# Attention row-maximum path: one whole-row score buffer and one reduction per row tile

A Trainium2 kernel in raw Bass, reviewed for correctness before it was run.

## The reference

~~~python
import numpy as np
import jax
import jax.numpy as jnp
def _softmax(x, axis=-1):
    return jax.nn.softmax(x, axis=axis)
def _gelu(x):
    return jax.nn.gelu(x, approximate=True)
def _silu(x):
    return jax.nn.silu(x)
def _sigmoid(x):
    return jax.nn.sigmoid(x)
def _layernorm(x, axis=-1, eps=1e-05):
    m = jnp.mean(x, axis=axis, keepdims=True)
    v = jnp.var(x, axis=axis, keepdims=True)
    return (x - m) / jnp.sqrt(v + eps)
def _scatter_add(tgt, idx, src, axis=0):
    return tgt.at[idx].add(src)
def _segment_sum(src, seg, n):
    return jax.ops.segment_sum(src, seg, n)
kernel_name = 'mk_adj_preln_d1_adj_r2_5029d9'
def setup_inputs(seed: int=0):
    np.random.seed(seed)
    _w = jnp.asarray
    def _rec_inputs():
        import jax
        import jax.numpy as jnp
        _gk = jax.random.key(seed)
        x = -0.0005207 + 1.001 * jax.random.normal(jax.random.fold_in(_gk, 1), (2048, 256), jnp.float32)
        _w = (1.0 + jnp.arange(2048, dtype=jnp.float32)) ** (-0.5)
        _w = _w / _w.mean()
        _pij = jnp.clip(0.00390625 * _w[:, None] * _w[None, :], 0.0, 1.0)
        _a = jax.random.uniform(jax.random.fold_in(_gk, 2), (2048, 2048)) < _pij
        adj = _a.astype(jnp.int32)
        _nm = jnp.ones((2048,), dtype=bool)
        nodemask = jnp.where(_nm, 1.0, 0.0).astype(jnp.int32)
        return (x, adj, nodemask)
    x, adj, nodemask = _rec_inputs()
    def _L0_gnn_setup():
        import jax, jax.numpy as jnp
        import numpy as np
        D = 256
        H = 8
        HD = D // H
        EPS = 1e-05
        NEG = -1e+30
        def layer_norm(x, scale, bias):
            mu = jnp.mean(x, axis=-1, keepdims=True)
            var = jnp.mean(jnp.square(x - mu), axis=-1, keepdims=True)
            return (x - mu) * jax.lax.rsqrt(var + EPS) * scale + bias
        key = jax.random.key(seed)
        ks = jax.random.split(key, 16)
        S = T = 2048
        inp = {'h_source': jax.random.normal(ks[0], (S, D), jnp.float32), 'h_target': jax.random.normal(ks[1], (T, D), jnp.float32), 'edge_mask': jax.random.randint(ks[2], (T, S), 0, 2, jnp.int32), 'source_mask': jnp.ones((S,), jnp.int32), 'target_mask': jnp.ones((T,), jnp.int32), 'ln1_scale': jnp.ones((D,), jnp.float32), 'ln1_bias': jnp.zeros((D,), jnp.float32), 'Wq': jax.random.normal(ks[3], (D, D), jnp.float32) / np.sqrt(D), 'bq': jnp.zeros((D,), jnp.float32), 'Wk': jax.random.normal(ks[4], (D, D), jnp.float32) / np.sqrt(D), 'bk': jnp.zeros((D,), jnp.float32), 'Wv': jax.random.normal(ks[5], (D, D), jnp.float32) / np.sqrt(D), 'bv': jnp.zeros((D,), jnp.float32), 'Wo': jax.random.normal(ks[6], (D, D), jnp.float32) / np.sqrt(D), 'bo': jnp.zeros((D,), jnp.float32), 'ln2_scale': jnp.ones((D,), jnp.float32), 'ln2_bias': jnp.zeros((D,), jnp.float32), 'W1': jax.random.normal(ks[7], (D, 4 * D), jnp.float32) / np.sqrt(D), 'W2': jax.random.normal(ks[8], (4 * D, D), jnp.float32) / np.sqrt(4 * D)}
        return inp
    _L0_gnn_all = _L0_gnn_setup()
    _L0_gnn_in = {k: v for k, v in _L0_gnn_all.items() if k in ('h_target', 'ln1_scale', 'ln1_bias', 'Wq', 'bq', 'Wk', 'bk', 'Wv', 'bv', 'Wo', 'bo', 'ln2_scale', 'ln2_bias', 'W1', 'W2')}
    del _L0_gnn_all
    return {'x': x, 'adj': adj, 'nodemask': nodemask, 'L0_gnn_h_target': _L0_gnn_in['h_target'], 'L0_gnn_ln1_scale': _L0_gnn_in['ln1_scale'], 'L0_gnn_ln1_bias': _L0_gnn_in['ln1_bias'], 'L0_gnn_Wq': _L0_gnn_in['Wq'], 'L0_gnn_bq': _L0_gnn_in['bq'], 'L0_gnn_Wk': _L0_gnn_in['Wk'], 'L0_gnn_bk': _L0_gnn_in['bk'], 'L0_gnn_Wv': _L0_gnn_in['Wv'], 'L0_gnn_bv': _L0_gnn_in['bv'], 'L0_gnn_Wo': _L0_gnn_in['Wo'], 'L0_gnn_bo': _L0_gnn_in['bo'], 'L0_gnn_ln2_scale': _L0_gnn_in['ln2_scale'], 'L0_gnn_ln2_bias': _L0_gnn_in['ln2_bias'], 'L0_gnn_W1': _L0_gnn_in['W1'], 'L0_gnn_W2': _L0_gnn_in['W2']}
def reference(x, adj, nodemask, L0_gnn_h_target, L0_gnn_ln1_scale, L0_gnn_ln1_bias, L0_gnn_Wq, L0_gnn_bq, L0_gnn_Wk, L0_gnn_bk, L0_gnn_Wv, L0_gnn_bv, L0_gnn_Wo, L0_gnn_bo, L0_gnn_ln2_scale, L0_gnn_ln2_bias, L0_gnn_W1, L0_gnn_W2):
    import jax
    import jax.numpy as jnp
    def _L0_gnn_ref(h_source, h_target, edge_mask, source_mask, target_mask, ln1_scale, ln1_bias, Wq, bq, Wk, bk, Wv, bv, Wo, bo, ln2_scale, ln2_bias, W1, W2):
        import jax, jax.numpy as jnp
        import numpy as np
        D = 256
        H = 8
        HD = D // H
        EPS = 1e-05
        NEG = -1e+30
        def layer_norm(x, scale, bias):
            mu = jnp.mean(x, axis=-1, keepdims=True)
            var = jnp.mean(jnp.square(x - mu), axis=-1, keepdims=True)
            return (x - mu) * jax.lax.rsqrt(var + EPS) * scale + bias
        smask = (source_mask == 1)[:, None]
        tmask = (target_mask == 1)[:, None]
        hs = layer_norm(h_source, ln1_scale, ln1_bias)
        ht = layer_norm(h_target, ln1_scale, ln1_bias)
        hs = jnp.where(smask, hs, 0.0)
        ht = jnp.where(tmask, ht, 0.0)
        T, S = (ht.shape[0], hs.shape[0])
        q = (ht @ Wq + bq).reshape(T, H, HD) / jnp.sqrt(jnp.float32(HD))
        k = (hs @ Wk + bk).reshape(S, H, HD)
        v = (hs @ Wv + bv).reshape(S, H, HD)
        logits = jnp.einsum('thd,shd->hts', q, k)
        logits = jnp.where(edge_mask[None] != 0, logits, NEG)
        probs = jax.nn.softmax(logits, axis=-1)
        ctx = jnp.einsum('hts,shd->thd', probs, v).reshape(T, D)
        attn = ctx @ Wo + bo
        attn = jnp.where(tmask, attn, 0.0)
        ht = ht + attn
        ht = layer_norm(ht, ln2_scale, ln2_bias)
        ht = jnp.where(tmask, ht, 0.0)
        ff = jax.nn.gelu(ht @ W1) @ W2
        return ht + ff
    h = jnp.maximum(_layernorm(x, axis=-1), 0.0)
    x = x + _L0_gnn_ref(h, L0_gnn_h_target, adj, nodemask, nodemask, L0_gnn_ln1_scale, L0_gnn_ln1_bias, L0_gnn_Wq, L0_gnn_bq, L0_gnn_Wk, L0_gnn_bk, L0_gnn_Wv, L0_gnn_bv, L0_gnn_Wo, L0_gnn_bo, L0_gnn_ln2_scale, L0_gnn_ln2_bias, L0_gnn_W1, L0_gnn_W2)
    return x
_drawn_inputs = setup_inputs
def setup_inputs(seed=0):
    import zlib
    import numpy as np
    out = dict(_drawn_inputs(seed))
    spreads = {'L0_gnn_ln1_scale': (1.0, 0.2),
     'L0_gnn_ln1_bias': (0.0, 0.1),
     'L0_gnn_bq': (0.0, 0.415),
     'L0_gnn_bk': (0.0, 0.8),
     'L0_gnn_bv': (0.0, 0.1),
     'L0_gnn_bo': (0.0, 0.1),
     'L0_gnn_ln2_scale': (1.0, 0.2),
     'L0_gnn_ln2_bias': (0.0, 0.1)}
    factors = {}
    for name, (base, spread) in spreads.items():
        noise = np.random.default_rng([zlib.crc32(name.encode()), seed]).standard_normal(out[name].shape)
        drawn = base * np.exp(spread * noise) if base else spread * noise
        out[name] = jnp.asarray(drawn.astype(out[name].dtype))
    for name, factor in factors.items():
        out[name] = (out[name] * factor).astype(out[name].dtype)
    return out
~~~

## The kernel before

This version passed the check below.

Parts that the change does not touch are left out, as marked.

~~~python
from contextlib import ExitStack
import concourse.bass as bass
from concourse import mybir
F32 = mybir.dt.float32
F16 = mybir.dt.float16
BF16 = mybir.dt.bfloat16
I32 = mybir.dt.int32
ALU = mybir.AluOpType
ACT = mybir.ActivationFunctionType
P = 128
N = 2048
D = 256
H = 8
HD = D // H
F = 4 * D
NT = N // P
DC = D // P
FC = F // P
TB = 512
TT = TB // P
NTB = N // TB
UNITS = NTB * H
STEPS = NT
PAIRS = STEPS // 2
AHEAD = 3
SHIFT_ROW = 3 * HD
VW = 2 * HD + 1
VS = VW + 1
CTX_TB = TT * H * VW
BLK32 = TT * N // 2
NEG = -1e30
EPS = 1e-5
INV_SQRT_HD = float(HD) ** -0.5
SHIFT_MAX = 60000.0
NORM_AT = (NTB - 1) * BLK32 + CTX_TB + TT * D
CREDIT = 2
# ... lines 37 to 41 left out
def gnn_kernel(nc, x, adj, nodemask, h_target, ln1_scale, ln1_bias, Wq, bq, Wk, bk, Wv, bv, Wo, bo,
               ln2_scale, ln2_bias, W1, W2, out):
    with ExitStack() as top:
        def sb(stack, name, shape, dt):
            return stack.enter_context(nc.sbuf_tensor(name, shape, dt))
        def psum(stack, name, shape, dt=F32):
            return stack.enter_context(nc.psum_tensor(name, shape, dt))
        def sem(name):
            return top.enter_context(nc.semaphore(name))
# ... lines 51 to 74 left out
def prologue(nc, sb, psum, sem, g):
# ... lines 76 to 79 left out
    with ExitStack() as mem:
# ... lines 81 to 106 left out
        WEIGHTS = 9 * 16
# ... lines 108 to 126 left out
        with nc.Block() as block:
            @block.sync
            def _(sp):
                for rows, dst, here in ((x, src, src_in), (h_target, tgt, tgt_in)):
                    for c in range(NTB):
                        sp.dma_start(dst[:, c * TT:(c + 1) * TT, :],
                                     rows[c * TB:(c + 1) * TB, :].rearrange("(t p) d -> p t d", p=P)).then_inc(here[c], 16)
                for i, w in enumerate((g["Wk"], g["Wv"])):
                    sp.dma_start(wkv[:, :, i, :], w.rearrange("(c p) n -> p c n", p=P)).then_inc(wts_in, 16)
                sp.dma_start(wq[:, :, :], g["Wq"].rearrange("(c p) n -> p c n", p=P)).then_inc(wts_in, 16)
                for i, b in enumerate((g["bk"], g["bv"])):
                    sp.dma_start(bias_kv[:, i, :], bcast_rows(b)).then_inc(wts_in, 16)
                sp.dma_start(bias_q[:, :], bcast_rows(g["bq"])).then_inc(wts_in, 16)
                with nc.allow_non_contiguous_dma(reason="small vectors, one element per partition"):
                    sp.dma_start(ln1_g[:, :], g["ln1_scale"].rearrange("(c p) -> p c", p=P)).then_inc(wts_in, 16)
                    sp.dma_start(ln1_b[:, :], g["ln1_bias"].rearrange("(c p) -> p c", p=P)).then_inc(wts_in, 16)
                    sp.dma_start(node_i[:, :], nodemask.rearrange("(t p) -> p t", p=P)).then_inc(wts_in, 16)
                with sp.Fori(0, NT) as m:
                    for h in range(2):
                        sp.wait_ge(mask_done, 2 * m + h + 1)
                        sp.wait_ge(adj_here[h], 16 * m + 1)
                        sp.dma_start(adj_half(m, h), adj[bass.ds(m * P, P), h * N // 2:(h + 1) * N // 2]).then_inc(adj_here[h], 16)
            @block.gpsimd
            def _(pool):
# ... lines 151 to 181 left out
            def _(act):
# ... lines 183 to 185 left out
                with act.Fori(0, NTB) as i:
                    for t in range(TT):
                        nb = bass.ds(i * TT + t, 1)
                        nc.scalar.activation(src[:, nb, :], src[:, nb, :], ACT.Relu, bias=nshift[:, nb],
                                             scale=rstd[:, nb]).then_inc(relu_done, 1)
                act.wait_ge(var_ready, 2)
                nc.scalar.activation(rstd[:, :], tmp[:, 3, :], ACT.Sqrt).then_inc(std_ready, 1)
# ... lines 193 to 210 left out
                def degrees(m, h):
                    act.wait_ge(adj_here[h], 16 * (m + 1) + 1)
                    nc.scalar.activation(mask_half(m, h), adj_half(m, h), ACT.Square,
                                         accum_out=deg_half[:, bass.ds(m, 1), h]).then_inc(deg_ready, 1)
                def pair(i, kind, last=False):
                    for b in range(2):
                        if not last or b == 0:
# ... lines 218 to 231 left out
            def _(dve):
# ... lines 233 to 240 left out
                def spread(cols, done):
# ... lines 242 to 249 left out
                    link(nc.vector.scalar_tensor_tensor(out=t1, in0=t0, scalar=D / 4.0, in1=t1, op0=ALU.mult, op1=ALU.add))
                    nc.vector.tensor_scalar(t3, t1, 1.0 / D, EPS, ALU.mult, ALU.add).then_inc(var_ready, 1)
                def invert(cols, done):
                    dve.wait_ge(std_ready, done)
# ... lines 254 to 275 left out
                dve.wait_ge(wts_in, WEIGHTS)
                link(nc.vector.tensor_scalar(node_f[:, :], node_i[:, :], 1.0, None, ALU.is_equal))
                invert(both, 2)
                def project(n, b, kind):
                    dve.wait_ge(proj_ready, n + 1 + CREDIT)
                    dve.wait_ge(stack_ready, n + 1)
                    if kind == "source":
                        dve.wait_ge(v_lo, n + 1)
                        for k, done in enumerate((k_ready, kv_ready)):
                            nc.vector.scalar_tensor_tensor(
                                out=kvf[b][:, k, :], in0=proj[b][:, k, :], scalar=node_f[:, bass.ds(n, 1)],
                                in1=bias_kv[:, k, :], op0=ALU.mult, op1=ALU.add).then_inc(done, 1)
                        return
                    m = n - NT
                    dve.wait_ge(v_lo, NT + CREDIT)
                    nc.vector.scalar_tensor_tensor(out=kvf[b][:, 1, :], in0=proj[b][:, 0, :],
                                                   scalar=node_f[:, bass.ds(m, 1)], in1=bias_q[:, :],
                                                   op0=ALU.mult, op1=ALU.add).then_inc(kv_ready, 1)
                    dve.wait_ge(kv_ready, n + 1 + CREDIT)
                    dve.wait_ge(scale_ready, m + 1)
                    nc.vector.tensor_scalar(kvf[b][:, 0, :], kvf[b][:, 1, :], q_scale[:, bass.ds(m, 1)], None,
                                            ALU.mult).then_inc(k_ready, 1)
                def edge_scales(m):
                    nb = bass.ds(m, 1)
                    dve.wait_ge(deg_ready, 2 * m + 2)
                    nc.vector.tensor_tensor(deg[:, nb], deg_half[:, nb, 0], deg_half[:, nb, 1], ALU.add).then_inc(deg_sum, 1)
                    dve.wait_ge(deg_sum, m + 1)
                    nc.vector.tensor_scalar(q_scale[:, nb], deg[:, nb], 0.0, INV_SQRT_HD, ALU.is_gt, ALU.mult).then_inc(scale_ready, 1)
# ... lines 304 to 311 left out
                def k_place(n):
                    return kT[:, :, bass.ds(n * P, P)]
                def q_place(i, t):
                    return qT[:, bass.ds(i * H, H), t * P:(t + 1) * P]
                def tile(n, i, b, kind, ahead, before):
                    if ahead is not None:
                        normalize(n + 2, b, ahead)
                    if b == 0:
                        edge_scales(i)
                    project(n, b, kind)
                    if before is not None:
                        stack_out(n - 1, 1 - b, before)
                    make_mask(i, b)
# ... lines 325 to 328 left out
                for n in range(2):
                    normalize(n, n, src)
                tile(0, 0, 0, "source", src, None)
                tile(1, 0, 1, "source", src, k_place(0))
                with dve.Fori(1, NT // 2 - 1) as i:
                    source_pair(i, src)
                source_pair(NT // 2 - 1, tgt)
                def target_block(blk, first, ahead=TT):
                    for t in range(TT):
                        n = blk * TT + t + NT
                        tile(n, blk * (TT // 2) + t // 2 + NT // 2, t % 2, "target", tgt if t < ahead else None,
                             first if t == 0 else q_place(blk, t - 1))
                target_block(0, k_place(NT - 1))
                with dve.Fori(1, NTB - 1) as blk:
                    target_block(blk, q_place(blk - 1, TT - 1))
                target_block(NTB - 1, q_place(NTB - 2, TT - 1), TT - 2)
                stack_out(2 * NT - 1, 1, q_place(NTB - 1, TT - 1))
                dve.wait_ge(stT_done, 2 * NT + CREDIT)
            @block.tensor
            def _(pe):
                for s in (nT_ready, proj_ready, kv_ready, stack_ready, stT_ready, stT_done, v_lo, tp_ready):
                    pe.sem_inc(s, CREDIT)
                for s in adj_here:
                    pe.sem_inc(s, 1)
                pe.wait_ge(ident_made, 11)
                pe.wait_ge(wts_in, WEIGHTS)
                wkv_c = wkv[:, :, :, :].rearrange("p c k d -> p c (k d)")
                def turn(n, b):
                    pe.wait_ge(norm_done, n + 1)
                    pe.wait_ge(nT_ready, n + 1)
                    for c in range(DC):
                        last = nc.tensor.transpose(tpose[b][:, c, :], normed[b][:, c * P:(c + 1) * P], ident32[:, :])
                    last.then_inc(tp_ready, 1)
                def project(n, b, w, width):
                    pe.wait_ge(nT_ready, n + 1 + CREDIT)
                    pe.wait_ge(kv_ready, n + 1)
                    for c in range(DC):
                        last = nc.tensor.matmul(proj[b][:, 0:width, :].rearrange("p k d -> p (k d)"), nT[b][:, c, :],
                                                w[:, c, :], start=(c == 0), stop=(c == DC - 1))
                    last.then_inc(proj_ready, 1)
                def turn_stack(n, b):
                    pe.wait_ge(stack_ready, n + 1 + CREDIT)
                    pe.wait_ge(stT_done, n + 1)
                    for h in range(H):
                        last = nc.tensor.transpose(stackT[b][:, h, :], stack[b][:, h, :], ident16[:, :])
                    last.then_inc(stT_ready, 1)
                def step(n, b, w, width, first=False, ahead=True):
                    if ahead:
                        turn(n + 1, 1 - b)
                    project(n, b, w, width)
                    if not first:
                        turn_stack(n - 1, 1 - b)
                kv, q = (wkv_c, 2), (wq[:, :, :], 1)
                turn(0, 0)
                step(0, 0, *kv, first=True)
                step(1, 1, *kv)
                with pe.Fori(1, NT // 2) as i:
                    for b in range(2):
                        step(2 * i + b, b, *kv)
                with pe.Fori(NT // 2, NT - 1) as i:
                    for b in range(2):
                        step(2 * i + b, b, *q)
                for b in range(2):
                    step(2 * NT - 2 + b, b, *q, ahead=b == 0)
                turn_stack(2 * NT - 1, 1)
def attention(nc, sb, psum, sem, g):
    kT, qT, v_sb, mask_nat, mask_ctx = g["kT"], g["qT"], g["v_sb"], g["mask_nat"], g["mask_ctx"]
    ident16, identb = g["ident16"], g["identb"]
    SLOTS = 4
    MASK_UNITS = UNITS - H
    PER_UNIT = NT // H
    LEAD = 2
    VECTOR_LO = (0, 3, 5, 8, 11, 13)
    POOL_LO = tuple(m for m in range(STEPS) if m not in VECTOR_LO)
    with ExitStack() as mem:
        mask_T = sb(mem, "mask_T", [P, 2, NT, TB], BF16)
        prob = sb(mem, "prob", [P, SLOTS, TB], F32)
        prob_lo = sb(mem, "prob_lo", [P, SLOTS, TB], F16)
        masked = g["weights"][:, DC * D:DC * D + N // 2].bitcast(BF16).rearrange("p (i s) -> p i s", i=2)
        half_max = sb(mem, "half_max", [P, PAIRS], F32)
        row_max = sb(mem, "row_max", [P, TT], F32)
        shift = sb(mem, "shift", [P, TT, SHIFT_ROW + 1], F16)
        score = [psum(mem, f"score{i}", [P, TB]) for i in range(2)]
        early = [psum(mem, f"early{i}", [P, N // 2]) for i in range(2)]
        ctx = psum(mem, "ctx", [P, TT, VW])
        turned = psum(mem, "turned", [P, TB])
        turned_b = turned[:, :].bitcast(BF16)[:, 0:TB]
        first_b = [score[i][:, :].bitcast(BF16)[:, 0:TB] for i in range(2)]
        score_ready = sem("score_ready")
        exp_done = sem("exp_done")
        lo_vector, lo_pool = sem("lo_vector"), sem("lo_pool")
        ctx_done = sem("ctx_done")
        ctx_out = sem("ctx_out")
        early_ready = sem("early_ready")
        max_done = sem("max_done")
        small = sem("small")
        shift_zero, shift_ready = sem("shift_zero"), sem("shift_ready")
        row_ready, row_done = sem("row_ready"), sem("row_done")
        norm_step = sem("norm_step")
        next_in = sem("next_in")
        mT_ready, mT_done = sem("mT_ready"), sem("mT_done")
        def prob_hi(slot):
            return prob[:, slot, :].bitcast(BF16).rearrange("p (t two) -> p t two", two=2)[:, :, 1]
        def every_unit(eng, unit):
            with eng.Fori(0, MASK_UNITS) as u:
                unit(u, True, True, True)
            with eng.Fori(MASK_UNITS, UNITS - LEAD) as u:
                unit(u, False, True, True)
            unit(UNITS - 2, False, False, True)
            unit(UNITS - 1, False, False, False)
        with nc.Block() as block:
            @block.sync
            def _(sp):
                sp.dma_start(g["wo"][:, :, :], g["Wo"].rearrange("(c p) n -> p c n", p=P)).then_inc(next_in, 16)
                sp.wait_ge(max_done, UNITS * PAIRS + 2)
                for i, v in enumerate(("ln1_scale", "ln1_bias", "bo", "ln2_scale", "ln2_bias")):
                    sp.dma_start(g["vecs"][:, i, :], bcast_rows(g[v])).then_inc(next_in, 16)
                for k in range(NTB):
                    at = k * BLK32 + CTX_TB
                    sp.dma_start(mask_ctx[:, at:at + TT * D].rearrange("p (t d) -> p t d", d=D),
                                 g["h_target"][k * TB:(k + 1) * TB, :].rearrange("(t p) d -> p t d", p=P)).then_inc(next_in, 16)
                sp.wait_ge(next_in, (6 + NTB) * 16)
            @block.tensor
            def _(pe):
                pe.sem_inc(ctx_done, SLOTS)
                def scores(u, m, at=None):
                    n = u * STEPS + m
                    if m == 0:
                        pe.wait_ge(row_done, u + 1)
                    pe.wait_ge(exp_done, n + 1)
                    nc.tensor.matmul(score[m % 2][:, :], kT[:, bass.ds(u % H, 1), m * P:(m + 1) * P],
                                     qT[:, bass.ds(u, 1), :], start=True, stop=False)
                    nc.tensor.matmul(score[m % 2][:, :], identb[:, :], mask_T[:, bass.ds((u // H) % 2, 1), m, :],
                                     start=False, stop=True).then_inc(score_ready, 1)
                def early_scores(w, s):
                    k, half = s // 2, s % 2
                    if half == 0:
                        pe.wait_ge(max_done, w * PAIRS + k + 1)
                    last = nc.tensor.matmul(early[k % 2][:, half * TB:(half + 1) * TB],
                                            qT[:, bass.ds(w, 1), (s // 4) * P:(s // 4 + 1) * P],
                                            kT[:, bass.ds(w % H, 1), (s % 4) * TB:(s % 4 + 1) * TB], start=True, stop=True)
                    if half == 1:
                        last.then_inc(early_ready, 1)
                def shift_row(w, masks):
                    pe.wait_ge(shift_ready, w + 1)
                    pe.wait_ge(mT_done, masks + 1)
                    for t in range(TT):
                        last = nc.tensor.matmul(turned[0:SHIFT_ROW + 1, t * P:(t + 1) * P], shift[:, t, :], ident16[:, :],
                                                start=True, stop=True)
                    last.then_inc(row_ready, 1)
                def turn_mask(blk, st, bank):
                    for t in range(TT):
                        last = nc.tensor.transpose(
                            bank[:, t * P:(t + 1) * P],
                            mask_nat[:, bass.ds(blk * TT + t, 1), bass.ds(st * P, P)].rearrange("p t s -> p (t s)"),
                            identb[:, :])
                    last.then_inc(mT_ready, 1)
                def context(u, m):
                    if m == 0:
                        pe.wait_ge(ctx_out, u + 1)
                    if m in VECTOR_LO:
                        pe.wait_ge(lo_vector, u * len(VECTOR_LO) + VECTOR_LO.index(m) + 1)
                    else:
                        pe.wait_ge(lo_pool, u * len(POOL_LO) + POOL_LO.index(m) + 1)
                    for t in range(TT):
                        cols = slice(t * P, (t + 1) * P)
                        v_h = v_sb[:, m, bass.ds(u % H, 1), 0:VW]
                        nc.tensor.matmul(ctx[:, t, :], prob_hi(m % SLOTS)[:, cols], v_h, start=(m == 0 and t == 0),
                                         stop=False, skip_group_check=True)
                        last = nc.tensor.matmul(ctx[:, t, :], prob_lo[:, m % SLOTS, cols], v_h, start=False,
                                                stop=(m == STEPS - 1), skip_group_check=True)
                    last.then_inc(ctx_done, 1)
                for s in range(STEPS):
                    early_scores(0, s)
                    if s >= 2:
                        pe.wait_ge(mT_done, s)
                    turn_mask(0, s, first_b[s % 2])
                shift_row(0, NT)
                for s in range(STEPS):
                    early_scores(1, s)
                for m in range(AHEAD):
                    scores(0, m)
                def unit(u, mask, early_too, more):
                    turned_before = NT + PER_UNIT * u if mask else NT * NTB
                    for s in range(STEPS):
                        if s + AHEAD < STEPS:
                            scores(u, s + AHEAD)
                        elif more:
                            scores(u + 1, s + AHEAD - STEPS)
                        if early_too:
                            for q in ([0, 1] if s == 0 else [s + 1] if s + 1 < STEPS else []):
                                early_scores(u + LEAD, q)
                        context(u, s)
                        if s == 4 and more:
                            shift_row(u + 1, turned_before)
                        if mask and s in (7, 11):
                            k = (s - 7) // 4
                            pe.wait_ge(row_done, u + 2)
                            pe.wait_ge(mT_done, turned_before + k + 1)
                            turn_mask(u // H + 1, (u % H) * PER_UNIT + k, turned_b)
                every_unit(pe, unit)
            @block.scalar
            def _(act):
                def exponential(u, m):
                    n = u * STEPS + m
                    act.wait_ge(score_ready, n + 1)
                    act.wait_ge(ctx_done, n + 1)
                    nc.scalar.activation(prob[:, m % SLOTS, :], score[m % 2][:, :], ACT.Exp).then_inc(exp_done, 1)
                def mask_out(j, buf, st, bank):
                    act.wait_ge(mT_ready, j + 1)
                    nc.scalar.activation(mask_T[:, bass.ds(buf, 1), bass.ds(st, 1), :].rearrange("p b s t -> p (b s t)"),
                                         bank, ACT.Copy).then_inc(mT_done, 1)
                def row_out(w):
                    act.wait_ge(row_ready, w + 1)
                    nc.scalar.activation(qT[SHIFT_ROW:SHIFT_ROW + 1, bass.ds(w, 1), :].rearrange("p u t -> p (u t)"),
                                         turned[SHIFT_ROW:SHIFT_ROW + 1, :], ACT.Copy).then_inc(row_done, 1)
                def context_out(u):
                    act.wait_ge(ctx_done, (u + 1) * STEPS + SLOTS)
                    dst = mask_ctx[:, bass.ds((u // H) * BLK32, CTX_TB)].rearrange("p (t h w) -> p t h w", t=TT, h=H)
                    nc.scalar.activation(dst[:, :, bass.ds(u % H, 1), :].rearrange("p t h w -> p t (h w)"), ctx[:, :, :],
                                         ACT.Copy).then_inc(ctx_out, 1)
                act.sem_inc(exp_done, 2)
                act.sem_inc(ctx_out, 1)
                act.sem_inc(mT_done, 1)
                with act.Fori(0, NT // 2) as i:
                    for b in range(2):
# ... lines 555 to 558 left out
                def unit(u, mask, early_too, more):
                    for s in range(STEPS):
                        if s + AHEAD < STEPS:
                            exponential(u, s + AHEAD)
                        elif more:
                            exponential(u + 1, s + AHEAD - STEPS)
                        if s == 5 and more:
                            row_out(u + 1)
                        if mask and s in (8, 12):
                            k = (s - 8) // 4
                            mask_out(NT + PER_UNIT * u + k, (u // H + 1) % 2, (u % H) * PER_UNIT + k,
                                     turned_b)
                    context_out(u)
                every_unit(act, unit)
            def low_part(eng, u, m, done):
                eng.wait_ge(exp_done, u * STEPS + m + 3)
                eng.tensor_tensor(prob_lo[:, m % SLOTS, :], prob[:, m % SLOTS, :], prob_hi(m % SLOTS),
                                  ALU.subtract).then_inc(done, 1)
            @block.gpsimd
            def _(pool):
                FIRST = [m for m in POOL_LO if m < 4]
                for m in FIRST:
                    low_part(nc.gpsimd, 0, m, lo_pool)
                def unit(u, mask, early_too, more):
                    for m in POOL_LO:
                        if m not in FIRST:
                            low_part(nc.gpsimd, u, m, lo_pool)
                    if more:
                        for m in FIRST:
                            low_part(nc.gpsimd, u + 1, m, lo_pool)
                every_unit(pool, unit)
            @block.vector
            def _(dve):
                def maxima(w, k, blk):
                    dve.wait_ge(early_ready, w * PAIRS + k + 1)
                    dve.wait_ge(max_done, w * PAIRS + k + 1)
                    dve.nop(nofuse=True)
                    half = slice((k % 2) * (N // 2), (k % 2 + 1) * (N // 2))
                    nc.vector.tensor_tensor_reduce(out=masked[:, k % 2, :], in0=early[k % 2][:, :],
                                                   in1=mask_nat[:, blk * TT + k // 2, half], scale=1.0, scalar=-3.0e38,
                                                   op0=ALU.add, op1=ALU.max, accum_out=half_max[:, k:k + 1]).then_inc(max_done, 1)
                def negated(w):
                    dve.wait_ge(max_done, (w + 1) * PAIRS + 2)
                    pair = half_max[:, :].rearrange("p (t two) -> p t two", two=2)
                    nc.vector.tensor_tensor(row_max[:, :], pair[:, :, 0], pair[:, :, 1], ALU.max).then_inc(small, 1)
                    dve.wait_ge(small, w + 1)
                    if not (isinstance(w, int) and w == 0):
                        dve.wait_ge(row_ready, w)
                    nc.vector.tensor_scalar(shift[:, :, SHIFT_ROW], row_max[:, :], -1.0, -SHIFT_MAX, ALU.mult,
                                            ALU.max).then_inc(shift_ready, 1)
                dve.sem_inc(max_done, 2)
                nc.vector.memset(shift[:, :, :], 0.0).then_inc(shift_zero, 1)
                dve.wait_ge(shift_zero, 1)
                for w in range(LEAD):
                    for k in range(PAIRS):
                        maxima(w, k, 0)
                    negated(w)
                low_part(nc.vector, 0, 0, lo_vector)
                def normalize():
                    dve.wait_ge(ctx_out, (NTB - 1) * H + 1)
                    dve.wait_ge(max_done, UNITS * PAIRS + 2)
                    for k in range(NTB - 1):
                        raw = raw_context(mask_ctx, k)
                        nc.vector.reciprocal(g["rden"][:, k, :], raw[:, :, VW - 1]).then_inc(norm_step, 1)
                        yield
                        nc.vector.tensor_tensor(raw[:, :, 0:HD], raw[:, :, 0:HD], raw[:, :, HD:2 * HD], ALU.add).then_inc(norm_step, 1)
                        yield
                        dve.wait_ge(norm_step, 3 * k + 2)
                        nc.vector.tensor_tensor(normed_context(mask_ctx, k).rearrange("p t (h d) -> p (t h) d", h=H),
                                                raw[:, :, 0:HD], g["rden"][:, k, :].unsqueeze(2).to_broadcast([P, TT * H, HD]),
                                                ALU.mult).then_inc(norm_step, 1)
                        yield
                norms = normalize()
                def unit(u, blk, more):
                    for k in range(PAIRS):
                        if blk is not None:
                            maxima(u + LEAD, k, blk)
                        for m in (2 * k + 3, 2 * k + 4):
                            if m in VECTOR_LO:
                                low_part(nc.vector, u, m, lo_vector)
                            elif m == STEPS and more:
                                low_part(nc.vector, u + 1, 0, lo_vector)
                        if blk is None:
                            next(norms, None)
                    if blk is not None:
                        negated(u + LEAD)
                for blk in range(NTB):
                    with dve.Fori(max(blk * H - LEAD, 0), (blk + 1) * H - LEAD) as u:
                        unit(u, blk, True)
                unit(UNITS - 2, None, True)
                unit(UNITS - 1, None, False)
def epilogue(nc, sb, psum, sem, g):
    mask_ctx, node_f, rden, ident32 = g["mask_ctx"], g["node_f"], g["rden"], g["ident32"]
    ht_shift, ht_rstd = g["nshift"][:, NT:], g["rstd"][:, NT:]
    wo, vecs = g["wo"], g["vecs"]
    LN1_G, LN1_B, BO, LN2_G, LN2_B = range(5)
    with ExitStack() as mem:
        xin = sb(mem, "xin", [P, NT, D], F32)
        w1 = sb(mem, "w1", [P, DC, F], F32)
        w2 = sb(mem, "w2", [P, FC, D], F32)
        w1_hi, w1_lo = (sb(mem, f"w1_{p}", [P, DC, F], F16) for p in ("hi", "lo"))
        w2_hi, w2_lo = (sb(mem, f"w2_{p}", [P, FC, D], F16) for p in ("hi", "lo"))
        csum = sb(mem, "csum", [P, TT * H, HD], F32)
        cnorm = sb(mem, "cnorm", [P, TT, D], F32)
        cT = sb(mem, "cT", [P, DC, TB], F32)
        h2 = sb(mem, "h2", [P, TT, D], F32)
        h2_hi, h2_lo = (sb(mem, f"h2_{p}", [P, DC, TB], F16) for p in ("hi", "lo"))
        gelu = sb(mem, "gelu", [P, 2, TB], F32)
        g_hi, g_lo = (sb(mem, f"g_{p}", [P, 2, FC, TB], F16) for p in ("hi", "lo"))
        yout = [sb(mem, f"yout{i}", [P, D], F32) for i in range(2)]
        stats = sb(mem, "stats2", [P, NT, 6], F32)
        tmp = sb(mem, "tmp2", [P, 4, NT], F32)
        mean = sb(mem, "mean2", [P, NT], F32)
        rstd = sb(mem, "rstd2", [P, NT], F32)
        tp = [psum(mem, f"tp{c}", [P, TB]) for c in range(DC)]
        row = [psum(mem, f"row{i}", [P, D]) for i in range(2)]
        up = [psum(mem, f"up{i}", [P, TB]) for i in range(2)]
        w1_in, w2_in, x_in = sem("w1_in"), sem("w2_in"), sem("x_in")
        link_s, bias_ready = sem("link_s"), sem("bias_ready")
# ... lines 678 to 692 left out
        def scale_targets(eng, k):
            eng.wait_ge(centred, TT * (k + 1))
            eng.tensor_tensor(res(k), res(k), wide(LN1_G), ALU.mult).then_inc(scaled[k], 1)
            eng.wait_ge(scaled[k], 1)
            eng.tensor_tensor(res(k), res(k), wide(LN1_B), ALU.add).then_inc(ht_ready[k], 1)
        with nc.Block() as block:
            @block.sync
            def _(sp):
                sp.dma_start(w1[:, :, :], g["W1"].rearrange("(c p) n -> p c n", p=P)).then_inc(w1_in, 16)
                sp.dma_start(w2[:, :, :], g["W2"].rearrange("(c p) n -> p c n", p=P)).then_inc(w2_in, 16)
                sp.dma_start(xin[:, :, :], g["x"].rearrange("(t p) d -> p t d", p=P)).then_inc(x_in, 16)
                out_rows = g["out"].rearrange("(i two p) d -> p i two d", two=2, p=P)
                with sp.Fori(0, NT // 2) as i:
                    for b in range(2):
                        sp.wait_ge(y_out, 2 * i + b + 1 + CREDIT)
                        sp.dma_start(out_rows[:, bass.ds(i, 1), b, :], yout[b][:, :]).then_inc(stored[b], 16)
                for b in range(2):
                    sp.wait_ge(stored[b], (NT // 2) * 16)
            @block.gpsimd
            def _(pool):
                nc.gpsimd.tensor_tensor(vecs[:, LN1_B, :], vecs[:, LN1_B, :], vecs[:, BO, :], ALU.add).then_inc(bias_ready, 1)
                pool.wait_ge(bias_ready, 1)
                for k in range(1, NTB):
# ... lines 716 to 721 left out
                for k in range(NTB):
                    pool.wait_ge(h2_ready, k + 1)
                    nc.gpsimd.tensor_tensor(xin[:, bass.ds(k * TT, TT), :], xin[:, bass.ds(k * TT, TT), :], h2[:, :, :],
                                            ALU.add).then_inc(res_ready, 1)
            @block.scalar
            def _(act):
                def centre(k):
                    for t in range(TT):
                        nb = bass.ds(k * TT + t, 1)
                        r = mask_ctx[:, bass.ds(k * BLK32 + CTX_TB + t * D, D)]
                        nc.scalar.activation(r, r, ACT.Identity, bias=ht_shift[:, nb], scale=ht_rstd[:, nb]).then_inc(centred, 1)
                def context_T(k):
                    for c in range(DC):
# ... lines 735 to 738 left out
                def h2_high(k):
                    for c in range(DC):
                        act.wait_ge(tp_ready2, DC * (NTB + k) + c + 2)
                        if k > 0 and c == 0:
                            act.wait_ge(up_ready, FC * k)
                        nc.scalar.activation(h2_hi[:, c, :], tp[c][:, :], ACT.Copy).then_inc(h2_hi_ready, 1)
                def deviation(a, b, done):
                    act.wait_ge(var2, done)
                    cols = slice(a * TT, b * TT)
                    nc.scalar.activation(rstd[:, cols], tmp[:, 3, cols], ACT.Sqrt).then_inc(std2, 1)
                centre(0)
# ... lines 750 to 762 left out
                for k in range(NTB):
                    for f in range(FC):
# ... lines 765 to 769 left out
                        act.wait_ge(gelu_ready, j + 1 + CREDIT)
                        if k >= 2 and f == 0:
                            act.wait_ge(row_ready2, 1 + NT + TT * (k - 1))
                        nc.scalar.activation(g_hi[:, k % 2, f, :], gelu[:, f % 2, :], ACT.Copy).then_inc(g_hi_ready, 1)
# ... lines 774 to 776 left out
            def _(dve):
# ... lines 778 to 782 left out
                def add_rows(k):
                    dve.wait_ge(ht_ready[k], 1)
                    for t in range(TT):
                        n = k * TT + t
                        r = mask_ctx[:, bass.ds(k * BLK32 + CTX_TB + t * D, D)]
                        dve.wait_ge(row_ready2, n + 2)
                        nc.vector.tensor_tensor(r, row[t % 2][:, :], r, ALU.add).then_inc(row_read, 1)
                        dve.wait_ge(row_read, n + 1 + CREDIT)
                        nc.vector.bn_stats(stats[:, bass.ds(n, 1), :], r).then_inc(stat2, 1)
                def spread(a, b):
# ... lines 793 to 801 left out
                    link(nc.vector.scalar_tensor_tensor(out=t1, in0=t0, scalar=D / 4.0, in1=t1, op0=ALU.mult, op1=ALU.add))
                    nc.vector.tensor_scalar(t3, t1, 1.0 / D, EPS, ALU.mult, ALU.add).then_inc(var2, 1)
                def invert(a, b, done):
                    cols = slice(a * TT, b * TT)
# ... lines 806 to 835 left out
                def store_rows(k):
                    dve.wait_ge(res_ready, k + 1)
                    for t in range(TT):
# ... lines 839 to 841 left out
                        if i > 0:
                            dve.wait_ge(stored[b], 16 * i)
                        nc.vector.tensor_tensor(yout[b][:, :], row[b][:, :], xin[:, n, :], ALU.add).then_inc(y_out, 1)
                dve.wait_ge(bias_ready, 1)
                scale_targets(nc.vector, 0)
# ... lines 847 to 944 left out
_INS = ["x", "adj", "nodemask", "L0_gnn_h_target", "L0_gnn_ln1_scale", "L0_gnn_ln1_bias", "L0_gnn_Wq", "L0_gnn_bq",
        "L0_gnn_Wk", "L0_gnn_bk", "L0_gnn_Wv", "L0_gnn_bv", "L0_gnn_Wo", "L0_gnn_bo", "L0_gnn_ln2_scale",
        "L0_gnn_ln2_bias", "L0_gnn_W1", "L0_gnn_W2"]
def kernel(**inputs):
# ... lines 949 to 954 left out
    for name in _INS:
        a = np.ascontiguousarray(inputs[name])
        arrays[f"in_{name}"] = a
        args.append(nc.dram_tensor(f"in_{name}", a.shape, mb.dt.from_np(a.dtype), kind="ExternalInput").ap())
    out = nc.dram_tensor("out_y", (N, D), mb.dt.from_np(np.dtype("float32")), kind="ExternalOutput").ap()
# ... lines 960 to 963 left out
~~~

## The change

The change computes each row's softmax shift from a whole 2048-column score row instead of two halves. TensorE fills one four-bank PSUM tensor `early` with four matmuls. VectorE then does one `tensor_tensor_reduce` per row tile, straight into `row_max`. This halves the number of reductions and removes `half_max`, the combining `tensor_tensor` and the `small` semaphore. The `max_done` and `early_ready` counts are rescaled from eight per unit to four.

~~~diff
--- before.py
+++ after.py
@@ -403,14 +403,13 @@
     with ExitStack() as mem:
         mask_T = sb(mem, "mask_T", [P, 2, NT, TB], BF16)
         prob = sb(mem, "prob", [P, SLOTS, TB], F32)
         prob_lo = sb(mem, "prob_lo", [P, SLOTS, TB], F16)
-        masked = g["weights"][:, DC * D:DC * D + N // 2].bitcast(BF16).rearrange("p (i s) -> p i s", i=2)
-        half_max = sb(mem, "half_max", [P, PAIRS], F32)
+        masked = g["weights"][:, DC * D:DC * D + N // 2].bitcast(BF16)
         row_max = sb(mem, "row_max", [P, TT], F32)
         shift = sb(mem, "shift", [P, TT, SHIFT_ROW + 1], F16)
         score = [psum(mem, f"score{i}", [P, TB]) for i in range(2)]
-        early = [psum(mem, f"early{i}", [P, N // 2]) for i in range(2)]
+        early = psum(mem, "early", [P, N])
         ctx = psum(mem, "ctx", [P, TT, VW])
         turned = psum(mem, "turned", [P, TB])
         turned_b = turned[:, :].bitcast(BF16)[:, 0:TB]
         first_b = [score[i][:, :].bitcast(BF16)[:, 0:TB] for i in range(2)]
@@ -420,9 +419,8 @@
         ctx_done = sem("ctx_done")
         ctx_out = sem("ctx_out")
         early_ready = sem("early_ready")
         max_done = sem("max_done")
-        small = sem("small")
         shift_zero, shift_ready = sem("shift_zero"), sem("shift_ready")
         row_ready, row_done = sem("row_ready"), sem("row_done")
         norm_step = sem("norm_step")
         next_in = sem("next_in")
@@ -439,9 +437,9 @@
         with nc.Block() as block:
             @block.sync
             def _(sp):
                 sp.dma_start(g["wo"][:, :, :], g["Wo"].rearrange("(c p) n -> p c n", p=P)).then_inc(next_in, 16)
-                sp.wait_ge(max_done, UNITS * PAIRS + 2)
+                sp.wait_ge(max_done, UNITS * TT + 1)
                 for i, v in enumerate(("ln1_scale", "ln1_bias", "bo", "ln2_scale", "ln2_bias")):
                     sp.dma_start(g["vecs"][:, i, :], bcast_rows(g[v])).then_inc(next_in, 16)
                 for k in range(NTB):
                     at = k * BLK32 + CTX_TB
@@ -460,15 +458,15 @@
                                      qT[:, bass.ds(u, 1), :], start=True, stop=False)
                     nc.tensor.matmul(score[m % 2][:, :], identb[:, :], mask_T[:, bass.ds((u // H) % 2, 1), m, :],
                                      start=False, stop=True).then_inc(score_ready, 1)
                 def early_scores(w, s):
-                    k, half = s // 2, s % 2
-                    if half == 0:
-                        pe.wait_ge(max_done, w * PAIRS + k + 1)
-                    last = nc.tensor.matmul(early[k % 2][:, half * TB:(half + 1) * TB],
-                                            qT[:, bass.ds(w, 1), (s // 4) * P:(s // 4 + 1) * P],
-                                            kT[:, bass.ds(w % H, 1), (s % 4) * TB:(s % 4 + 1) * TB], start=True, stop=True)
-                    if half == 1:
+                    t, part = s // TT, s % TT
+                    if part == 0:
+                        pe.wait_ge(max_done, w * TT + t + 1)
+                    last = nc.tensor.matmul(early[:, part * TB:(part + 1) * TB],
+                                            qT[:, bass.ds(w, 1), t * P:(t + 1) * P],
+                                            kT[:, bass.ds(w % H, 1), part * TB:(part + 1) * TB], start=True, stop=True)
+                    if part == TT - 1:
                         last.then_inc(early_ready, 1)
                 def shift_row(w, masks):
                     pe.wait_ge(shift_ready, w + 1)
                     pe.wait_ge(mT_done, masks + 1)
@@ -515,10 +513,11 @@
                             scores(u, s + AHEAD)
                         elif more:
                             scores(u + 1, s + AHEAD - STEPS)
                         if early_too:
-                            for q in ([0, 1] if s == 0 else [s + 1] if s + 1 < STEPS else []):
-                                early_scores(u + LEAD, q)
+                            if s % TT == 0:
+                                for part in range(TT):
+                                    early_scores(u + LEAD, s + part)
                         context(u, s)
                         if s == 4 and more:
                             shift_row(u + 1, turned_before)
                         if mask and s in (7, 11):
@@ -588,36 +587,32 @@
                             low_part(nc.gpsimd, u + 1, m, lo_pool)
                 every_unit(pool, unit)
             @block.vector
             def _(dve):
-                def maxima(w, k, blk):
-                    dve.wait_ge(early_ready, w * PAIRS + k + 1)
-                    dve.wait_ge(max_done, w * PAIRS + k + 1)
+                def maxima(w, t, blk):
+                    dve.wait_ge(early_ready, w * TT + t + 1)
+                    dve.wait_ge(max_done, w * TT + t + 1)
                     dve.nop(nofuse=True)
-                    half = slice((k % 2) * (N // 2), (k % 2 + 1) * (N // 2))
-                    nc.vector.tensor_tensor_reduce(out=masked[:, k % 2, :], in0=early[k % 2][:, :],
-                                                   in1=mask_nat[:, blk * TT + k // 2, half], scale=1.0, scalar=-3.0e38,
-                                                   op0=ALU.add, op1=ALU.max, accum_out=half_max[:, k:k + 1]).then_inc(max_done, 1)
+                    nc.vector.tensor_tensor_reduce(out=masked[:, :], in0=early[:, :],
+                                                   in1=mask_nat[:, blk * TT + t, :], scale=1.0, scalar=-3.0e38,
+                                                   op0=ALU.add, op1=ALU.max, accum_out=row_max[:, t:t + 1]).then_inc(max_done, 1)
                 def negated(w):
-                    dve.wait_ge(max_done, (w + 1) * PAIRS + 2)
-                    pair = half_max[:, :].rearrange("p (t two) -> p t two", two=2)
-                    nc.vector.tensor_tensor(row_max[:, :], pair[:, :, 0], pair[:, :, 1], ALU.max).then_inc(small, 1)
-                    dve.wait_ge(small, w + 1)
+                    dve.wait_ge(max_done, (w + 1) * TT + 1)
                     if not (isinstance(w, int) and w == 0):
                         dve.wait_ge(row_ready, w)
                     nc.vector.tensor_scalar(shift[:, :, SHIFT_ROW], row_max[:, :], -1.0, -SHIFT_MAX, ALU.mult,
                                             ALU.max).then_inc(shift_ready, 1)
-                dve.sem_inc(max_done, 2)
+                dve.sem_inc(max_done, 1)
                 nc.vector.memset(shift[:, :, :], 0.0).then_inc(shift_zero, 1)
                 dve.wait_ge(shift_zero, 1)
                 for w in range(LEAD):
-                    for k in range(PAIRS):
-                        maxima(w, k, 0)
+                    for t in range(TT):
+                        maxima(w, t, 0)
                     negated(w)
                 low_part(nc.vector, 0, 0, lo_vector)
                 def normalize():
                     dve.wait_ge(ctx_out, (NTB - 1) * H + 1)
-                    dve.wait_ge(max_done, UNITS * PAIRS + 2)
+                    dve.wait_ge(max_done, UNITS * TT + 1)
                     for k in range(NTB - 1):
                         raw = raw_context(mask_ctx, k)
                         nc.vector.reciprocal(g["rden"][:, k, :], raw[:, :, VW - 1]).then_inc(norm_step, 1)
                         yield
@@ -630,10 +625,10 @@
                         yield
                 norms = normalize()
                 def unit(u, blk, more):
                     for k in range(PAIRS):
-                        if blk is not None:
-                            maxima(u + LEAD, k, blk)
+                        if blk is not None and k % 2 == 0:
+                            maxima(u + LEAD, k // 2, blk)
                         for m in (2 * k + 3, 2 * k + 4):
                             if m in VECTOR_LO:
                                 low_part(nc.vector, u, m, lo_vector)
                             elif m == STEPS and more:
~~~

## The check

The check is the build for the chip, then a run in the instruction-level simulator with its race detector on. The run must end, and the outputs must be finite and agree with the reference within bounds. The ways it can end:

A. it passes
B. a data race: two accesses to the same memory (SBUF, PSUM or DRAM) that nothing orders, a PSUM bank conflict among them
C. a semaphore race: a wait that different increments can meet, or an increment or clear that is not ordered with a wait and can change what the wait sees
D. deadlock or hang: instructions wait on each other for ever, whether the build finds the cycle, the simulator stops, or the run times out
E. NaN or inf turns up in an output or on the way
F. wrong values: finite, but they differ from the reference by more than the check allows
G. a read of memory that was never written or still holds another tile's data, or an access out of bounds
H. the build refuses the kernel: no space, an operand or instruction that the hardware rules do not allow, or a check of the builder such as low-precision accumulation
I. the chip stops the program with an error

## The review, before the run

**Space and shapes: safe.** `early` is 2048 fp32, or 8 KiB and four banks, the same total as the two old 4 KiB tensors. With two `score` banks, `ctx` and `turned`, PSUM still fills eight banks. Each matmul writes 512 columns, which is one bank. `masked` is 1024 fp32 words viewed as 2048 bf16, matching `early[:, :]` and `mask_nat[:, blk * TT + t, :]`.

**Counts: safe.** `max_done` starts at 1 and gains 4 × 32, ending at 129 = `UNITS * TT + 1`. Both final waits ask for exactly that. `negated(0)` asks for 5, which is the prime plus four. `early_ready` gains one per row tile and is awaited at `w * TT + t + 1`.

**`early` reuse: safe.** TensorE waits for `max_done >= w * TT + t + 1`, so every earlier reduction has finished before it overwrites the four banks. VectorE waits for `early_ready` before reading. No bank is shared in flight.

**`masked` write after write: safe.** The prime is now 1, so each reduction waits for the one before it.

**Deadlock: none found.** In unit u, TensorE issues row tile t at s = 4t, after context 4t-1. VectorE reaches that reduction at k = 2t, with low parts up to 4t+2 done. The latest scores those need are issued at s = 4t-1. TensorE at s = 4t waits for reduction t-1, whose scores were issued at s = 4t-4. The prelude interleaves correctly too, since VectorE's reductions there need nothing from the exponentials.

**`mask_nat` and the later DMAs: safe.** The DMAs into `mask_ctx` and `vecs` wait for all 128 reductions.

**Values: unchanged.** The maximum over 2048 equals the maximum of two halves. All four columns of `row_max` are written before they are read.

**`row_max`: least trust.** The reduction now writes `accum_out=row_max[:, t:t + 1]`, and `negated` reads the whole of `row_max` with `tensor_scalar(...).then_inc(shift_ready, 1)`. There is one copy. The next unit's reduction 0 must therefore follow that read.

- VectorE never waits on `shift_ready`. Its waits before the write are `early_ready` and `max_done`, and `max_done` counts only reductions, all of them issued before the read.
- Take `negated(1)` and then `maxima(2, 0)`. TensorE issues `early_scores(2, 0..3)` at s = 0 of unit 0 after `max_done >= 9`, which the eight reductions alone satisfy. `shift_row(1)`, which waits for `shift_ready >= 2`, comes only at s = 4, after `context(0, 4)`. Thus `early_ready >= 9` carries no knowledge of the read.
- The `low_part(nc.vector, 0, 0, ...)` between them waits for `exp_done >= 3`, which depends only on `shift_ready >= 1`.
- The same gap recurs in each later unit. Row tile 1 is also issued before `shift_row` at s = 4. In the prelude, `maxima(1, 0)` is covered, because `shift_row(0)` precedes `early_scores(1, 0)` on TensorE.

The old code closed this. `half_max` was read by the combining op and `wait_ge(small, w + 1)` followed at once. The next `row_max` write came after late score tiles issued behind `shift_row`.

Only program order on VectorE remains. The Trainium skill's VectorE page says the drain between VectorE ops does not make a same-engine read-after-write safe without a semaphore. It does not settle write-after-read, where in-order streaming probably keeps the values right. However, this kernel guards a same-engine write-after-write on `masked` with a wait on its own semaphore, which suggests the detector does not accept program order. If it accepts program order for a write after a read, the version passes.

Chances: A 36, B 54, C 3, D 3, E 0, F 1, G 1, H 2, I 0.

Forecast: B

## The result

The version failed with a data race.

~~~text
RaceCondition: Single-core race (core 0)
WRITE(row_max) without proper synchronization with prior op READ(row_max) which is DVE instruction #294, but this WRITE is only synchronized with DVE instructions through #293.
Prior Instruction I-3891 : DVE TensorScalarPtr wait:S[row_ready]>=1 out=[dt.float16@shift_set+96:[[388, 128], [97, 4]]] in=[dt.float32@row_max_set:[[4, 128], [1, 4]], -1, -60000] op0=AluOpType.mult reverse0=False op1=AluOpType.max reverse1=False apply_transpose=False is_tensor_scalar_addr=False is_scalar_tensor_tensor=False is_tensor_tensor_scan=False negate_second_output=False  update:S[shift_ready]++1
Current Instruction I-3908 : DVE TENSOR_TENSOR_REDUCE_ADD_MAX out=[dt.bfloat16@weights_set+1024:[[3584, 128], [1, 2048]], dt.float32@row_max_set:[[4, 128], [1, 1]]] in=[dt.float32@early_set:[[2048, 128], [1, 2048]], dt.bfloat16@mask_ctx_set+4352:[[37120, 128], [1, 2048]], -300000000000000000000000000000000000000, 1] isa_opcode=174 verify=True op_name=TENSOR_TENSOR_REDUCE_ADD_MAX rd1_en=True subdim=0 shape=CustomDveShape.TTSS imm2=0.0 row=1 perf_max=0 stateful=False 
~~~

## The repair

A later version passed the same check. Against the failing version:

~~~diff
--- before.py
+++ after.py
@@ -584,18 +584,20 @@
                             low_part(nc.gpsimd, u, m, lo_pool)
                     if more:
                         for m in FIRST:
                             low_part(nc.gpsimd, u + 1, m, lo_pool)
                 every_unit(pool, unit)
             @block.vector
             def _(dve):
                 def maxima(w, t, blk):
                     dve.wait_ge(early_ready, w * TT + t + 1)
+                    if t == 0 and not (isinstance(w, int) and w == 0):
+                        dve.wait_ge(shift_ready, w)
                     dve.wait_ge(max_done, w * TT + t + 1)
                     dve.nop(nofuse=True)
                     nc.vector.tensor_tensor_reduce(out=masked[:, :], in0=early[:, :],
                                                    in1=mask_nat[:, blk * TT + t, :], scale=1.0, scalar=-3.0e38,
                                                    op0=ALU.add, op1=ALU.max, accum_out=row_max[:, t:t + 1]).then_inc(max_done, 1)
                 def negated(w):
                     dve.wait_ge(max_done, (w + 1) * TT + 1)
                     if not (isinstance(w, int) and w == 0):
                         dve.wait_ge(row_ready, w)
~~~

## Why

The fault is a write after a read on one VectorE buffer. The change made the reduction write the row maximum directly, with `accum_out=row_max[:, t:t + 1]`. `negated` still reads all four columns of `row_max` in its `tensor_scalar`, and that read signals only `shift_ready`. From w = 2 on, no wait on VectorE before a unit's first reduction carries that signal.

**Which trip.** The prior instruction in the message waits on `row_ready>=1`, so it is `negated(1)` in the prelude, which emits `dve.wait_ge(row_ready, w)` with w = 1. The current instruction writes one column at the start of `row_max`, so t = 0. Its mask operand starts at 4352 in a row of 37120; the remaining 32768 are 16 tiles of 2048, so it reads the first mask tile of block 0. This is `maxima(2, 0, 0)` in the first trip of the unit loop, u = 0.

**The waits before it.**
- `max_done` must reach 2 × 4 + 0 + 1 = 9. The prime of 1 plus the eight prelude reductions gives 9, and all eight come before the read.
- `early_ready` must reach 9. TensorE issues `early_scores(2, 0..3)` at s = 0 of unit 0, itself waiting only for `max_done >= 9`. `shift_row(1)`, which waits for `shift_ready >= 2`, comes at s = 4.
- The `low_part` in between waits on `exp_done`, whose first exponential needs the shift of unit 0 and not that of unit 1.

VectorE is therefore known to have finished through the eighth reduction and no further. That fits "only synchronized with DVE instructions through #293", with the read as #294.

The step from `negated(0)` to `maxima(1, 0)` is covered: `shift_row(0, NT)` waits for `shift_ready >= 1` before TensorE issues `early_scores(1, s)`.

**Why the earlier version passed.** There `row_max` was written only by the combining `tensor_tensor`, after all eight reductions of the unit. The scores of the last reduction were issued after `shift_row` at s = 4, so `early_ready` and then `max_done` carried knowledge of the previous `shift_ready`. The reductions wrote `half_max`, whose reader was followed at once by `dve.wait_ge(small, w + 1)`. Removing `half_max` and `small` moved the first `row_max` write of each unit from w = 2 on ahead of `shift_row`.

**The repair.** Two lines are added: `if t == 0 and not (isinstance(w, int) and w == 0):` and `dve.wait_ge(shift_ready, w)`. For w = 2 the wait needs two increments, so `negated(0)` and `negated(1)` must both have completed. Testing at t = 0 is enough, because the other three reductions follow the same wait in the VectorE stream. In the loop w is not an int, so the wait is always emitted there. At w = 0 there is no earlier read.

This cures the ordering and does more than silence the check: the write cannot start before the read has completed. It adds no cycle, since the increments come from instructions earlier in the same VectorE stream. Nothing else in the failing version changed. The whole-row `early`, the bf16 `masked` view and the new `max_done` counts all stayed and passed.

**Not settled.** The detector stopped at its first report. That row tile 0 of the later units had the same gap follows from the code and was not run separately. Whether the detector would have flagged row tile 1 is open: its scores are issued before `shift_row`, but its `max_done` wait counts the reduction of row tile 0, which comes after the read in the VectorE stream.

## On a chip

Nothing shown settles whether the chip would go wrong: the Trainium skill's VectorE page measures stale data for a same-engine read after write without a semaphore, but does not cover a write after a read. Harm looks unlikely by inference, because the tensor engine page calls VectorE's queue strict FIFO and the earlier instruction reads only four values per partition, while the later one accumulates over 2048 elements. The failure shown is the detector's.

## The review in hindsight

The review forecast B and named the buffer, both instructions and the unit that the tool reported. The deciding step was asking which semaphore records that the `tensor_scalar` has finished reading, and then checking each wait before the next write: "`max_done` counts only reductions, all of them issued before the read."

It also followed the cross-engine route. It placed `early_scores(2, 0..3)` at s = 0 and `shift_row(1)` at s = 4, so `early_ready` could not carry the read. It used the same route to clear `maxima(1, 0)`, which the run did not flag, and to explain why the earlier version was ordered.

It left 36 on a pass because it was unsure whether the detector accepts program order on one engine for a write after a read. It weighed that against the self-wait that guards `masked`, and the run confirmed that program order is not accepted. No flaw shows in the argument for row tile 0; the remark on row tile 1 leaves out that its `max_done` wait counts reduction 0, which comes after the read in the VectorE stream.

## What to carry to other kernels

When a change removes an intermediate buffer and lets a producer write its consumer's input directly, find the semaphore that the last reader increments and check that the next writer waits on it, even when both are on one engine. A semaphore count that the producer's instructions issued before the reader already satisfy says nothing about the reader. Ordering may have come indirectly through another engine, so place that engine's wait against the new, earlier position of the write. This detector does not accept program order on VectorE for a write after a read.
